# A change to a kernel

A Trainium2 kernel in raw Bass. Each change is traced through the code before it is run; then its result is given, and at the end why.

## The inputs

From the reference program:

~~~python
kernel_name = 'mk_decoder_preln_d4_seqx_r8_7ec63b'
~~~

The reference program's inputs, by name, type and shape:

~~~text
x: float32 [1, 1024, 128]
ctx_1024: float32 [1, 6404, 128]
mask_BxS2_bf1: bool [1, 6404]
mask_Bx1x1xS2_ik0: int32 [1, 1, 1, 6404]
L0_attn_W_Q: float32 [128, 128]
L0_attn_W_K: float32 [128, 128]
L0_attn_W_V: float32 [128, 128]
L0_attn_W_O: float32 [128, 128]
L0_xattn_Wq: float32 [128, 1024]
L0_xattn_bq: float32 [1024]
L0_xattn_Wk: float32 [128, 1024]
L0_xattn_bk: float32 [1024]
L0_xattn_Wv: float32 [128, 1024]
L0_xattn_bv: float32 [1024]
L0_xattn_Wo: float32 [1024, 128]
L0_xattn_bo: float32 [128]
L0_ffn_w1_w: float32 [512, 128]
L0_ffn_w1_s: float32 [512]
L0_ffn_w2_w: float32 [512, 128]
L0_ffn_w2_s: float32 [512]
L0_ffn_h1_w: float32 [512, 512]
L0_ffn_h1_s: float32 [512]
L0_ffn_h2_w: float32 [512, 512]
L0_ffn_h2_s: float32 [512]
L0_ffn_w3_w: float32 [128, 512]
L0_ffn_w3_s: float32 [128]
L1_attn_Wq: float32 [128, 1024]
L1_attn_bq: float32 [1024]
L1_attn_Wk: float32 [128, 1024]
L1_attn_bk: float32 [1024]
L1_attn_Wv: float32 [128, 1024]
L1_attn_bv: float32 [1024]
L1_attn_Wo: float32 [1024, 128]
L1_attn_bo: float32 [128]
L1_xattn_Wq: float32 [128, 128]
L1_xattn_Wkv: float32 [128, 256]
L1_ffn_W1: float32 [512, 128]
L1_ffn_b1: float32 [512]
L1_ffn_W2: float32 [128, 512]
L1_ffn_b2: float32 [128]
L2_attn_W_in: float32 [192, 128]
L2_attn_W_gate: float32 [192, 128]
L2_attn_conv_w: float32 [192, 1, 4]
L2_attn_conv_b: float32 [192]
L2_attn_W_out: float32 [128, 192]
L2_attn_rg_in_w: float32 [192, 192]
L2_attn_rg_in_b: float32 [192]
L2_attn_rg_gate_w: float32 [192, 192]
L2_attn_rg_gate_b: float32 [192]
L2_attn_forget_lambda: float32 [192]
L2_attn_mlp_gate_w: float32 [192, 128]
L2_attn_mlp_up_w: float32 [192, 128]
L2_attn_mlp_down_w: float32 [128, 192]
L2_attn_norm1_w: float32 [128]
L2_attn_norm2_w: float32 [128]
L2_xattn_Wq: float32 [128, 128]
L2_xattn_Wk: float32 [128, 128]
L2_xattn_Wv: float32 [128, 128]
L2_xattn_Wo: float32 [128, 128]
L2_ffn_sim_matrix: float32 [128, 16]
L2_ffn_gates: float32 [16]
L2_ffn_q_proj: float32 [16, 128, 128]
L2_ffn_k_proj: float32 [16, 128, 128]
L2_ffn_v_proj: float32 [16, 128, 128]
L2_ffn_o_proj: float32 [16, 128, 128]
L3_attn_W_Q: float32 [8, 16, 16]
L3_attn_W_K: float32 [8, 16, 16]
L3_attn_W_V: float32 [8, 16, 16]
L3_attn_W_G: float32 [128, 128]
L3_attn_W_O: float32 [128, 128]
L3_attn_gn_weight: float32 [128]
L3_attn_gn_bias: float32 [128]
L3_xattn_Wq: float32 [128, 128]
L3_xattn_bq: float32 [128]
L3_xattn_Wk: float32 [128, 128]
L3_xattn_bk: float32 [128]
L3_xattn_Wv: float32 [128, 128]
L3_xattn_bv: float32 [128]
L3_xattn_Wo: float32 [128, 128]
L3_xattn_bo: float32 [128]
L3_ffn_gate: float32 [128, 8]
L3_ffn_experts_w1: float32 [8, 128, 512]
L3_ffn_experts_w2: float32 [8, 512, 128]
L3_ffn_experts_w3: float32 [8, 128, 512]
~~~

## The kernel

This version passes the check below. Parts that the changes do not touch are left out, as marked.

~~~python
from contextlib import ExitStack
import math
import numpy as np
import concourse.bass as bass
from concourse import mybir
F32 = mybir.dt.float32
BF16 = mybir.dt.bfloat16
I32 = mybir.dt.int32
U32 = mybir.dt.uint32
ALU = mybir.AluOpType
ACT = mybir.ActivationFunctionType
AX = mybir.AxisListType.X
D = 128
S = 1024
HALF = 512
TOK_TILES = S // 128
CHUNK = 512
TPC = CHUNK // 128
# ... lines 19 to 25 left out
    def up(self):
        self.n += 1
        return self.sem, 1
# ... lines 29 to 31 left out
    def at(self, k):
        assert k > 0
        return self.sem, self.base + k
# ... lines 35 to 41 left out
        self.nc, self.ctx, self.semaphores, self.idle, self.tiles = nc, ctx, {}, [], 0
        self.ps = ctx.enter_context(nc.psum_tensor("ps", [128, 8, HALF], F32))
# ... lines 44 to 66 left out
def layer_norm(k, src, dst, tmp, center=True, weight=None, after=None):
    nc, ps, C = k.nc, k.ps, k.consts
# ... lines 69 to 88 left out
    def act():
        for h, sl in enumerate(HALVES):
            if center:
                nc.scalar.wait_ge(*centered.at(h + 1))
            elif after:
# ... lines 94 to 120 left out
    nc, ps = k.nc, k.ps
# ... lines 122 to 136 left out
        for half, sl in enumerate(HALVES):
# ... lines 138 to 148 left out
        for half, sl in enumerate(HALVES):
# ... lines 150 to 154 left out
        for half, sl in enumerate(HALVES):
# ... lines 156 to 160 left out
        for half, sl in enumerate(HALVES):
# ... lines 162 to 166 left out
        for half, sl in enumerate(HALVES):
# ... lines 168 to 170 left out
        for half, sl in enumerate(HALVES):
# ... lines 172 to 174 left out
        for half, sl in enumerate(HALVES):
# ... lines 176 to 179 left out
        for half, sl in enumerate(HALVES):
# ... lines 181 to 184 left out
        for half, sl in enumerate(HALVES):
# ... lines 186 to 191 left out
    nc, ps = k.nc, k.ps
# ... lines 193 to 217 left out
    nc, ps = k.nc, k.ps
# ... lines 219 to 235 left out
        for half, sl in enumerate(HALVES):
# ... lines 237 to 239 left out
        for half, sl in enumerate(HALVES):
# ... lines 241 to 245 left out
        for half, sl in enumerate(HALVES):
# ... lines 247 to 250 left out
        for half, sl in enumerate(HALVES):
# ... lines 252 to 256 left out
def recurrent_block(k, io, X, stack):
    nc, ps = k.nc, k.ps
# ... lines 259 to 295 left out
        for half, sl in enumerate(HALVES):
# ... lines 297 to 299 left out
        for half, sl in enumerate(HALVES):
# ... lines 301 to 303 left out
        for half, sl in enumerate(HALVES):
# ... lines 305 to 310 left out
        for half, sl in enumerate(HALVES):
# ... lines 312 to 315 left out
    def gates_act():
        for half, sl in enumerate(HALVES):
            for m in range(T):
                nc.scalar.wait_ge(*in_mm.at(2 * half + m + 1))
                nc.scalar.copy(u_pad[:, m, K - 1 + sl.start:K - 1 + sl.stop], ps[0:R, 4 + 2 * half + m, :]).then_inc(*u_in.up())
        for half, sl in enumerate(HALVES):
# ... lines 322 to 324 left out
        for half, sl in enumerate(HALVES):
# ... lines 326 to 328 left out
        for half, sl in enumerate(HALVES):
# ... lines 330 to 366 left out
        for half, sl in enumerate(HALVES):
# ... lines 368 to 371 left out
        for half, sl in enumerate(HALVES):
# ... lines 373 to 379 left out
        for half, sl in enumerate(HALVES):
# ... lines 381 to 383 left out
        for half, sl in enumerate(HALVES):
            for m in range(T):
                nc.tensor.matmul(ps[0:R, 2 * half + m, :], lhsT=m_up[:, m * R:(m + 1) * R], rhs=h[:, sl], start=True, stop=True).then_inc(*up_mm.up())
        for half, sl in enumerate(HALVES):
# ... lines 388 to 392 left out
        for half, sl in enumerate(HALVES):
# ... lines 394 to 397 left out
        for half, sl in enumerate(HALVES):
# ... lines 399 to 402 left out
        for half, sl in enumerate(HALVES):
            nc.vector.wait_ge(*down_mm.at(half + 1))
            nc.vector.tensor_tensor(x[:, sl], x[:, sl], ps[:, 4 + 2 * half, :], ALU.add).then_inc(*x_down.up())
        for half, sl in enumerate(HALVES):
# ... lines 407 to 411 left out
def transpose_back(k, src, dst, parts, after, bank):
    nc, ps = k.nc, k.ps
# ... lines 414 to 420 left out
    def act():
        for h, sl in enumerate(HALVES):
            nc.scalar.wait_ge(*turned.at(h + 1))
            nc.scalar.copy(dst[:, sl], ps[0:parts, bank + h, :]).then_inc(*restored.up())
# ... lines 425 to 442 left out
def ffn_experts(k, io, X, stack):
    nc, ps = k.nc, k.ps
# ... lines 445 to 447 left out
     down_mm, weighed, x_added, turned, restored) = k("weights", "expert_in0", "expert_in1", "numbered", "zeroed", "logits_mm", "logits_set", "topped", "step",
# ... lines 449 to 456 left out
    top, both = k.tile(stack, "top", [128, TOK_TILES, 8]), k.tile(stack, "both", [128, TOK_TILES, 2])
# ... lines 458 to 549 left out
    def experts_act():
        for e in range(E):
            for half, sl in enumerate(HALVES):
# ... lines 553 to 558 left out
                if e == 0:
                    nc.scalar.wait_ge(*turned.at(half + 1))
                    nc.scalar.copy(wT[:, sl], ps[0:E, 3, :]).then_inc(*restored.up())
# ... lines 562 to 579 left out
        for half, sl in enumerate(HALVES):
# ... lines 581 to 586 left out
def values_by_token(k, h, w, heads, dv, V, after):
    nc, ps = k.nc, k.ps
    value_mm, values = k("value_mm", "values")
    width = min(HALF, heads * dv)
    per, n = width // dv, heads * dv // width
    def pe():
        for mark in after:
            nc.tensor.wait_ge(*mark)
        for j in range(TOK_TILES):
            for c in range(n):
# ... lines 597 to 599 left out
                nc.tensor.matmul(ps[:, 4 + i % 4, 0:width], lhsT=h[:, j * 128:(j + 1) * 128], rhs=w[:, c * width:(c + 1) * width],
                                 start=True, stop=True).then_inc(*value_mm.up())
    def act():
        for j in range(TOK_TILES):
            for c in range(n):
                i = j * n + c
                nc.scalar.wait_ge(*value_mm.at(i + 1))
                nc.scalar.copy(V[:, j, c * per:(c + 1) * per, 0:dv], ps[:, 4 + i % 4, 0:width].rearrange("p (h d) -> p h d", d=dv)).then_inc(*values.up())
# ... lines 608 to 610 left out
def cosformer(k, io, X, stack):
    nc, ps = k.nc, k.ps
    P, d, PER = 8, 64, 12
    (arrived, table_in, made, table_mm, table_scaled, table_set, qk_mm, q_set, k_set, value_mm, value_set, scored, weighted, weighed, summed, acc_copied,
     sums_mm, sums_step, spread_mm, scaled, out_mm, x_added) = k(
        "weights", "table_in", "made", "table_mm", "table_scaled", "table_set", "qk_mm", "q_set", "k_set", "value_mm", "value_set", "scored", "weighted", "weighed",
# ... lines 617 to 632 left out
    N = P * PER
    def unit(n):
# ... lines 635 to 637 left out
    def constants():
# ... lines 639 to 652 left out
        for half, sl in enumerate(HALVES):
# ... lines 654 to 656 left out
        nc.scalar.copy(table[:], ps[:, 6:8, :].rearrange("p a n -> p (a n)")).then_inc(*table_scaled.up())
# ... lines 658 to 661 left out
    def pe():
# ... lines 663 to 671 left out
        def keys(p):
            b = 4
            if p:
                take(4, k_set.at(p + 1))
            else:
                b = 6
                nc.tensor.wait_ge(*table_scaled.at(1))
            for half, sl in enumerate(HALVES):
                mm = nc.tensor.matmul(ps[:, b + half, :], lhsT=wk[:, p * 128:(p + 1) * 128], rhs=h[:, sl], start=True, stop=True)
            mm.then_inc(*qk_mm.up())
        def values(i, b):
            c, j = i // 4, 2 * (i % 4)
            take(b, value_set.at(i + 1))
            for x in range(2):
                mm = nc.tensor.matmul(ps[:, b + x, :], lhsT=h[:, (j + x) * 128:(j + x + 1) * 128], rhs=wv[:, c * HALF:(c + 1) * HALF], start=True, stop=True)
            mm.then_inc(*value_mm.up())
        def scores(n):
            p, c, kt, q, width = unit(n)
# ... lines 690 to 697 left out
        def products(n):
            p, c, kt, q, width = unit(n)
# ... lines 700 to 704 left out
            if n == 0 or n == PER * P // 2:
                nc.tensor.wait_ge(*value_set.at(4 if n == 0 else 8))
# ... lines 707 to 734 left out
        keys(0)
        for i in range(4):
            values(i, 2 * (i % 2))
        for n in range(N):
# ... lines 739 to 744 left out
            if p + 1 < P and u == 5:
                keys(p + 1)
# ... lines 747 to 760 left out
    def act():
        def copy_out(p, c):
# ... lines 763 to 765 left out
            nc.scalar.copy(Ur[:, p % 2, c, :], ps[:, 6 + c, :]).then_inc(*acc_copied.up())
# ... lines 767 to 782 left out
    def pool():
        for n in range(N):
            p, c, kt, q, width = unit(n)
# ... lines 786 to 794 left out
    def dve():
        def values(i, b):
            c, j = i // 4, 2 * (i % 4)
            nc.vector.wait_ge(*value_mm.at(i + 1))
            sl = slice(c * HALF, (c + 1) * HALF)
            nc.vector.tensor_tensor(V[:, j:j + 2, sl], ps[:, b:b + 2, :], bv[:, sl].unsqueeze(1).to_broadcast([128, 2, HALF]), ALU.add).then_inc(*value_set.up())
# ... lines 801 to 825 left out
        for n in range(N):
            p, c, kt, q, width = unit(n)
# ... lines 828 to 854 left out
def retention(k, io, X, stack):
    nc, ps = k.nc, k.ps
    H, d = 8, 16
    (arrived, made, sets_ready, qk_mm, rotating, q_set, k_set, value_mm, value_set, swish_mm, swished, scored, taken_dve, taken_act, weighed, zeroed,
     out_copied, means_mm, centered, squares, squares_mm, rooted, inverted, normal, out_mm, x_added) = k(
        "weights", "made", "sets_ready", "qk_mm", "rotating", "q_set", "k_set", "value_mm", "value_set", "swish_mm", "swished", "scored", "taken_dve", "taken_act",
# ... lines 861 to 892 left out
    def project_pe():
        nc.tensor.wait_ge(*arrived.all())
        nc.tensor.wait_ge(*made.at(3))
        for half, sl in enumerate(HALVES):
# ... lines 897 to 900 left out
        for j in range(TOK_TILES):
            mm = nc.tensor.matmul(ps[:, 4 + j // 4, (j % 4) * 128:(j % 4 + 1) * 128], lhsT=h[:, j * 128:(j + 1) * 128], rhs=w["W_V"][:], start=True, stop=True)
            if j % 4 == 3:
                mm.then_inc(*value_mm.up())
        for half, sl in enumerate(HALVES):
# ... lines 906 to 908 left out
        for half, sl in enumerate(HALVES):
# ... lines 910 to 922 left out
    def project_act():
        nc.scalar.wait_ge(*made.at(3))
        for part in range(2):
            nc.scalar.wait_ge(*value_mm.at(part + 1))
            src = ps[:, 4 + part, :].rearrange("p (j a g r) -> p j a g r", a=4, g=2, r=d)
            for g in range(2):
                nc.scalar.copy(V[:, 4 * part:4 * part + 4, :, g, 16 * g:16 * g + 16], src[:, :, :, g, :]).then_inc(*value_set.up())
        for half, sl in enumerate(HALVES):
# ... lines 931 to 943 left out
    def pe():
        def scores(n):
# ... lines 946 to 949 left out
            elif n == 2:
                nc.tensor.wait_ge(*value_set.at(4))
# ... lines 952 to 990 left out
        for half, sl in enumerate(HALVES):
            nc.tensor.wait_ge(*normal.at(3 * half + 3))
            nc.tensor.matmul(ps[:, 2 * half, :], lhsT=w["W_O"][:], rhs=O[:, sl], start=True, stop=True).then_inc(*out_mm.up())
    def act():
        def copy_out(half):
            nc.scalar.wait_ge(*weighed.at((second if half == 0 else len(units)) // 2))
            nc.scalar.copy(O[:, HALVES[half]], ps[:, 6 + half, :]).then_inc(*out_copied.up())
# ... lines 998 to 1003 left out
        for n in range(len(units)):
            if not diagonal(n):
# ... lines 1006 to 1008 left out
                nc.scalar.copy(Pr[:, n % 8, :, 0:width(n)], ps[:, 2 * (n % 3):2 * (n % 3) + 2, 0:width(n)]).then_inc(*taken_act.up())
# ... lines 1010 to 1046 left out
        for half, sl in enumerate(HALVES):
# ... lines 1048 to 1053 left out
def softmax_heads(k, Q, K, values, dv, O, heads, causal, heads_in, stack):
    nc, ps = k.nc, k.ps
    scored, shaded, maxed, exp_done, inverse, turned, act_turned, dve_turned, multiplied, out_done, head_in = k(
        "scored", "shaded", "maxed", "exp_done", "inverse", "turned", "act_turned", "dve_turned", "multiplied", "out_done", "head_in")
    N, room = heads * TOK_TILES, Q.shape[1]
# ... lines 1059 to 1117 left out
    def act():
        for n in range(N + 2):
# ... lines 1120 to 1126 left out
            if n >= 2:
                copies(nc.scalar, nc.scalar.copy, True, n - 2, act_turned)
# ... lines 1129 to 1161 left out
        self.mine, self.at, self.but = (k.tile(stack, n, [128, 4]) for n in ("mine", "at", "but"))
# ... lines 1163 to 1189 left out
def causal_attention(k, io, X, stack):
    nc, ps = k.nc, k.ps
# ... lines 1192 to 1194 left out
    maxima_mm, reduced, negated, turned, rows_set, scored, exp_done, selected, weighed, out_copied, zeroed = k(
        "maxima_mm", "reduced", "negated", "turned", "rows_set", "scored", "exp_done", "selected", "weighed", "out_copied", "zeroed")
# ... lines 1197 to 1234 left out
    for b in range(8):
        ms = m_of[b + 1] if b < 7 else []
        n = len(s_of[b])
        for x in range(0, n, 2):
            if x < n - 2:
                plan += [("maxima", m) for m in ms[len(ms) * x // (n - 2):len(ms) * (x + 2) // (n - 2)]]
            elif b < 7:
# ... lines 1242 to 1252 left out
        for half, sl in enumerate(HALVES):
# ... lines 1254 to 1259 left out
        for half, sl in enumerate(HALVES):
# ... lines 1261 to 1273 left out
    def project_act():
        nc.scalar.wait_ge(*sets.ready.at(1))
        for half, sl in enumerate(HALVES):
            nc.scalar.wait_ge(*rotating.at(6 * half + 6))
            nc.scalar.copy(K16[:, sl], raw["k"][:, sl]).then_inc(*k16_set.up())
            for g in range(4):
                nc.scalar.wait_ge(*q_set.at(4 * half + g + 1))
                nc.scalar.copy(Q16[:, g, sl], Qz[:, g, sl]).then_inc(*q16_set.up())
# ... lines 1282 to 1287 left out
    def pe():
# ... lines 1289 to 1348 left out
        for u, (kind, n) in enumerate(plan):
            if kind == "maxima":
                maxima(n, u % 3)
            elif kind == "turn":
# ... lines 1353 to 1373 left out
        for half in range(2):
            nc.tensor.wait_ge(*scaled.at(half + 1))
            nc.tensor.matmul(ps[:, 4 + half, :], lhsT=w["W_O"][:], rhs=On[:, half, :], start=True, stop=True).then_inc(*out_mm.up())
    def act():
        def copy_out(b):
            nc.scalar.wait_ge(*weighed.at(last_unit[b] // 2 + 1))
            nc.scalar.copy(Oc[:, blocks[b][0], blocks[b][1], :], ps[:, 6 + b % 2, :]).then_inc(*out_copied.up())
# ... lines 1381 to 1396 left out
    def dve():
        for u, (kind, n) in enumerate(plan):
# ... lines 1399 to 1414 left out
            elif kind == "turn":
# ... lines 1416 to 1423 left out
        for half, sl in enumerate(HALVES):
# ... lines 1425 to 1431 left out
        for half, sl in enumerate(HALVES):
# ... lines 1433 to 1439 left out
def attention_of_experts(k, io, X, stack):
    nc, ps = k.nc, k.ps
# ... lines 1442 to 1567 left out
        for half in range(2):
# ... lines 1569 to 1578 left out
    def project_act():
# ... lines 1580 to 1583 left out
        for half in range(2):
            nc.scalar.wait_ge(*values_turned.at(half + 1))
            nc.scalar.copy(V[:, 4 * half:4 * half + 4, :], ps[:, 6 + half, :].rearrange("p (j d) -> p j d", d=D)).then_inc(*values.up())
# ... lines 1587 to 1615 left out
        for half, sl in enumerate(HALVES):
# ... lines 1617 to 1621 left out
def cross_1(k, io, X, stack):
    nc, ps, ctx = k.nc, k.ps, k.context
    scale = 1.0 / math.sqrt(D)
    (arrived, zeroed, turned_mm, turned, query_mm, query_out, absorbed_mm, query_set, query16_set, keys16_set, value_mm, value_set, maxima_mm, reduced, least,
     parts_step, rows_mm, rows_set, scored, exp_done, summed, weighed, sums_mm, sums_inverted, scaled, x_added) = k(
        "weights", "zeroed", "turned_mm", "turned", "query_mm", "query_out", "absorbed_mm", "query_set", "query16_set", "keys16_set", "value_mm", "value_set",
# ... lines 1628 to 1664 left out
        for half, sl in enumerate(HALVES):
# ... lines 1666 to 1668 left out
        for half, sl in enumerate(HALVES):
            nc.tensor.wait_ge(*query_out.at(half + 1))
            nc.tensor.matmul(ps[:, half, :], lhsT=wkT[:], rhs=q[:, sl], start=True, stop=True).then_inc(*absorbed_mm.up())
    def query_act():
        nc.scalar.wait_ge(*turned_mm.at(1))
        nc.scalar.copy(wkT[:], ps[:, 6, 0:128]).then_inc(*turned.up())
        for half, sl in enumerate(HALVES):
            nc.scalar.wait_ge(*query_mm.at(half + 1))
            nc.scalar.copy(q[:, sl], ps[:, 4 + half, :]).then_inc(*query_out.up())
        for half, sl in enumerate(HALVES):
            nc.scalar.wait_ge(*query_set.at(half + 1))
            nc.scalar.copy(Q16[:, sl], Q[:, sl]).then_inc(*query16_set.up())
    def query_dve():
        for half, sl in enumerate(HALVES):
# ... lines 1683 to 1687 left out
    def pe():
# ... lines 1689 to 1701 left out
        def values(f):
            if f >= 4:
                nc.tensor.wait_ge(*value_set.at(f - 3))
            for x, t in enumerate(groups[f]):
                mm = nc.tensor.matmul(ps[:, f % 4, x * 128:(x + 1) * 128], lhsT=ctx.t[:, t * 128:(t + 1) * 128], rhs=wv[:], start=True, stop=True)
            mm.then_inc(*value_mm.up())
# ... lines 1708 to 1753 left out
        taken[0] = taken[2] = value_set.at(len(groups))
# ... lines 1755 to 1772 left out
    def act():
        for f, g in enumerate(groups):
            nc.scalar.wait_ge(*value_mm.at(f + 1))
            nc.scalar.copy(V[:, g[0]:g[-1] + 1, :].rearrange("p t e -> p (t e)"), ps[:, f % 4, 0:len(g) * 128]).then_inc(*value_set.up())
        for n in range(2 * U):
            half, u = n // U, n % U
            if n == 0:
                nc.scalar.wait_ge(*rows_mm.at(1))
                nc.scalar.copy(Qa[:, 0, :], ps[:, 4, :]).then_inc(*rows_set.up())
# ... lines 1782 to 1788 left out
            if n == U - 2:
                nc.scalar.wait_ge(*rows_mm.at(2))
                nc.scalar.copy(Qa[:, 1, :], ps[:, 4, :]).then_inc(*rows_set.up())
# ... lines 1792 to 1820 left out
        for half in range(2):
# ... lines 1822 to 1824 left out
        for half, sl in enumerate(HALVES):
# ... lines 1826 to 1837 left out
class Context:
# ... lines 1839 to 1845 left out
        self.t = k.tile(stack, "ctx", [128, self.padded])
# ... lines 1847 to 1849 left out
    def tiles_in(self, c):
        return min(TPC, self.tiles - TPC * c)
    def keys_in(self, c):
        return min(CHUNK, self.n_keys - CHUNK * c)
class MaskedContext:
    def __init__(self, k, io, ctx):
        nc = k.nc
        self.k, self.ctx, self.stack, self.early = k, ctx, ExitStack(), ExitStack()
        mask, n, tiles = io["mask_BxS2_bf1"], ctx.n_keys, ctx.tiles
        full, rest = n // 128, n % 128
        self.spread_in, self.tiles_in, self.padded, self.kept, self.dropped, self.added, self.mean_set, self.replaced, self.step, self.counted, self.bias_set = k.keep(
# ... lines 1861 to 1870 left out
        nc.scalar.dma_start(raw[0:full, :], mask[0:full * 128].rearrange("(c n) -> c n", n=128)).then_inc(*self.tiles_in.dma())
        if rest:
            nc.scalar.dma_start(raw[full:full + 1, 0:rest], mask[full * 128:n].unsqueeze(0)).then_inc(*self.tiles_in.dma())
# ... lines 1874 to 1876 left out
    def count(self):
        k, nc, raw, by_tile, tiles = self.k, self.k.nc, self.raw, self.by_tile, self.n_tiles
        nc.vector.wait_ge(*self.tiles_in.all())
# ... lines 1880 to 1929 left out
    def left(self):
# ... lines 1931 to 1942 left out
        if some:
            self.k.barrier(self.spread_in, self.tiles_in)
        self.early.close()
def cross_0(k, io, X, stack):
    nc, ps, ctx = k.nc, k.ps, k.context
    P, C, KT, d = 8, ctx.chunks, ctx.tiles, 64
    N, LAG = P * C, C + 1
    scale = 1.0 / math.sqrt(d)
    k.masked.left()
    (weights, zeroed, constant_mm, constant_set, reduced, key_mm, value_mm, query_mm, maxima_mm, rows_mm, sums_mm, out_mm, key_set, key_copied, value_set,
     query_set, query_copied, rows_step, rows_set, sums_set, scored, exp_done, weighed, acc_copied, summed0, summed1, inverse_step, x_added) = k(
        "weights", "zeroed", "constant_mm", "constant_set", "reduced", "key_mm", "value_mm", "query_mm", "maxima_mm", "rows_mm", "sums_mm", "out_mm", "key_set",
        "key_copied", "value_set", "query_set", "query_copied", "rows_step", "rows_set", "sums_set", "scored", "exp_done", "weighed", "acc_copied",
# ... lines 1956 to 1964 left out
    Vc = k.tile(stack, "Vc", [128, 3, CHUNK])
# ... lines 1966 to 1981 left out
    for e in (nc.tensor, nc.scalar, nc.vector):
        e.wait_ge(*weights.all())
    def turns():
        for g in range(-1, N + LAG + 3):
            j = g - LAG
            yield g, j, (ctx.tiles_in(j % C) if 0 <= j < N else TPC)
    def leads(g):
        return LAG <= g < N - 1 and g % C == C - 1
    def maxima_at(g, s, steps):
        if not 0 <= g < N:
            return []
        if leads(g):
            return [[(g, 0), (g, 1)], [(g, 2), (g, 3), (g, 4)], [(g, 5), (g, 6), (g, 7)], [(g + 1, 0), (g + 1, 1)]][s]
        own = [(g, q) for q in range(2 if leads(g - 1) else 0, 8)]
        return own[len(own) * s // steps:len(own) * (s + 1) // steps]
    def taken_off(i, q):
        if i < C and q in by_act:
            return copied.at(len(by_act) * i + by_act.index(q) + 1)
        return reduced.at((8 - len(by_act)) * min(i, C) + (sum(x not in by_act for x in range(q + 1)) if i < C else 8 * (i - C) + q + 1))
    def others_at(g, s):
        return [(item, p) for item, p in (("queries", query_pair(g, s)), ("first_rows", pair_for(g, s, C, 1)), ("second_rows", pair_for(g, s, C, 2)),
                ("sums", pair_for(g, s, LAG + C, 1)), ("output", weighted_pair(g, s, LAG + C + 4, 1, LAG + C + 2, 2))) if p is not None]
    def maxima_bank(g, s, steps, unit):
# ... lines 2005 to 2011 stand in the diff
    def query_pair(g, s):
        return 0 if (g, s) == (-1, 1) else pair_for(g, s, -2, 1)
    def weighted_pair(g, s, turn, step, last_turn, last_step):
        if (g, s) == (last_turn + C * (P - 1), last_step):
            return P - 1
        p = pair_for(g, s, turn, step)
        return None if p == P - 1 else p
    def behind(g, s, steps):
        return [unit for unit in maxima_at(g, s, steps)[1:] if g >= LAG and maxima_bank(g, s, steps, unit) == 0]
    tile_turns = {KT * (j // C) + TPC * (j % C) + s: (g, s, steps) for g, j, steps in turns() for s in range(steps) if 0 <= j < N}
    dve_seeds = [(t, half) for t in range(P * KT) for half in range(2) if t == 0 or half == (0 if others_at(*tile_turns[t - 1][0:2]) else 1) or half == 0 and behind(*tile_turns[t - 1])]
    act_seeds = [(t, half) for t in range(P * KT) for half in range(2) if (t, half) not in dve_seeds]
    def seeded(t, half):
        return seeded_by_dve.at(dve_seeds.index((t, half)) + 1) if (t, half) in dve_seeds else seeded_by_act.at(act_seeds.index((t, half)) + 1)
    def seed(engine, copy, t, half, signal):
        p = t // KT
        if t:
            engine.wait_ge(*exp_done.at(2 * (t - 1) + half + 1))
        if t % KT == 0:
            engine.wait_ge(*rows_set.at(2 * p + 2))
        copy(ps[:, 2 * half:2 * half + 2, :], seeds[:, p % 2, half]).then_inc(*signal.up())
    def key_bank(i):
        return 6 if i < LAG else 4
    def pe():
        taken = {0: [], 2: [], 4: [], 6: []}
        def take_banks(b, *when_free):
            for mark in taken[b]:
                nc.tensor.wait_ge(*mark)
            taken[b] = when_free
        def maxima(g, s, steps, unit):
            (i, q), b = unit, maxima_bank(g, s, steps, unit)
            take_banks(b, taken_off(i, q))
            if q == 0:
                nc.tensor.wait_ge(*key_copied.at(i + 1))
                nc.tensor.wait_ge(*query_copied.at(i // C + 1))
            n = ctx.keys_in(i % C) if b == 4 else CHUNK
            for a in range(2):
                mm = nc.tensor.matmul(ps[:, b + a, 0:n], lhsT=Qb[head(a), i // C % 2, q * 128:(q + 1) * 128], rhs=Kb[head(a), i % 2, 0:n], start=True, stop=True)
            mm.then_inc(*maxima_mm.up())
        def scores(j, s, half):
            t, p = KT * (j // C) + TPC * (j % C) + s, j // C
            if s == 0 and half == 0:
                nc.tensor.wait_ge(*key_set.at(j + 1))
                if j % C == 0:
                    nc.tensor.wait_ge(*query_set.at(p + 1))
            nc.tensor.wait_ge(*seeded(t, half))
            taken[2 * half] = [exp_done.at(2 * t + half + 1)]
            sl = HALVES[half]
            for a in range(2):
                mm = nc.tensor.matmul(ps[:, 2 * half + a, :], lhsT=Kr[head(a), j % 16, s * 128:(s + 1) * 128], rhs=Q[head(a), p % 3, sl], start=False, stop=True, skip_group_check=True)
            mm.then_inc(*scored.up())
        def products(t):
            p, kt = t // KT, t % KT
            j = p * C + kt // TPC
            if kt == 0:
                if p:
                    nc.tensor.wait_ge(*acc_copied.at(p))
                else:
                    take_banks(6)
                    nc.tensor.wait_ge(*constant_set.at(1))
                for half in range(2):
                    nc.tensor.matmul(ps[:, 6 + half, :], lhsT=zero_row[:, 0:128], rhs=zero_row[:], start=True, stop=True, skip_group_check=True)
            if kt % TPC == 0:
                nc.tensor.wait_ge(*value_set.at(j + 1))
            for half in range(2):
                nc.tensor.wait_ge(*exp_done.at(2 * t + half + 1))
                for a in range(2):
# ... lines 2079 to 2096 stand in the diff
                    mm = nc.tensor.matmul(ps[:, 5, s * 128:(s + 1) * 128], lhsT=ctx.t[:, at:at + 128], rhs=wv[:, p * 128:(p + 1) * 128], start=True, stop=True)
                mm.then_inc(*value_mm.up())
        def queries(p):
            take_banks(4, query_set.at(p + 1))
            for half, sl in enumerate(HALVES):
                mm = nc.tensor.matmul(ps[:, 4 + half, :], lhsT=wq[:, p * 128:(p + 1) * 128], rhs=h[:, sl], start=True, stop=True)
            mm.then_inc(*query_mm.up())
        def rows(p, half):
            take_banks(4, rows_set.at(2 * p + half + 1))
            nc.tensor.wait_ge(*rows_step.at(p + 1))
            for a in range(2):
                for q in range(4):
                    mm = nc.tensor.matmul(ps[:, 4 + a, q * 128:(q + 1) * 128], lhsT=neg[:, 4 * half + q, a:a + 1].to_broadcast([128, 128]), rhs=k.consts.ident16[:], start=True, stop=True)
            mm.then_inc(*rows_mm.up())
        def sums(p):
            take_banks(4, sums_set.at(p + 1))
            nc.tensor.wait_ge(*summed0.at(KT * (p + 1)))
            nc.tensor.wait_ge(*summed1.at(KT * (p + 1)))
            for half, Ps in enumerate((Ps0, Ps1)):
                for a in range(2):
                    mm = nc.tensor.matmul(ps[head(a), 4 + half, :], lhsT=ones_f[:], rhs=Ps[:, p % 2, a, :], start=True, stop=True)
            mm.then_inc(*sums_mm.up())
        def output(p):
            take_banks(4, x_added.at(p + 1))
            nc.tensor.wait_ge(*inverse_step.at(p + 1 if p < P - 1 else p + 9))
            for half, sl in enumerate(HALVES):
                mm = nc.tensor.matmul(ps[:, 4 + half, :], lhsT=wo[:, p, :], rhs=Ur[:, sl], start=True, stop=True)
            mm.then_inc(*out_mm.up())
        def constant():
            nc.tensor.wait_ge(*zeroed.at(1))
            for t in range(P):
                mm = nc.tensor.matmul(ps[:, 7, 0:1], lhsT=wo[:, t, :], rhs=bv[:, t:t + 1], start=t == 0, stop=t == P - 1)
            mm.then_inc(*constant_mm.up())
        for g, j, steps in turns():
            for s in range(steps):
                if (g, s) == (-1, 1):
                    nc.tensor.wait_ge(*normed[0])
                    nc.tensor.wait_ge(*normed[1])
                if (g, s) == (-1, 2):
                    constant()
                t = KT * (j // C) + TPC * (j % C) + s
                items = maxima_at(g, s, steps)
                others = others_at(g, s)
                last = behind(g, s, steps)
                between = [q for q in items[1:] if q not in last]
                for q in items[:1]:
# ... lines 2143 to 2155 stand in the diff
                for item, p in others:
                    if item in ("first_rows", "second_rows"):
                        rows(p, ("first_rows", "second_rows").index(item))
                    else:
# ... lines 2160 to 2166 stand in the diff
    def act():
        def exponential(j, s, half):
            t = KT * (j // C) + TPC * (j % C) + s
            nc.scalar.wait_ge(*scored.at(2 * t + half + 1))
            if t >= 4:
                nc.scalar.wait_ge(*weighed.at(t - 3))
                if half:
                    nc.scalar.wait_ge(*summed1.at(t - 3))
                else:
                    nc.scalar.wait_ge(*summed0.at(t - 3))
            kt = t % KT
            nc.scalar.activation(Pr[:, t % 4, half].rearrange("p a n -> p (a n)"), ps[:, 2 * half:2 * half + 2, :].rearrange("p a n -> p (a n)"), ACT.Exp,
                                 bias=key_bias[:, kt:kt + 1]).then_inc(*exp_done.up())
        pair = ps[:, 4:6, :].rearrange("p a n -> p (a n)")
        for g, j, steps in turns():
            for s in range(steps):
                for i, q in maxima_at(g, s, steps) if g < C else ():
                    if q in by_act:
                        m, n, b = len(by_act) * g + by_act.index(q), ctx.keys_in(g), maxima_bank(g, s, steps, (i, q))
                        nc.scalar.wait_ge(*maxima_mm.at(8 * g + q + 1))
                        if m >= 4:
                            nc.scalar.wait_ge(*folded.at(m - 3))
                        nc.scalar.copy(moved[:, m % 4, :, 0:n], ps[:, b:b + 2, 0:n]).then_inc(*copied.up())
                if 0 <= j < N:
                    exponential(j, s, 0)
                    exponential(j, s, 1)
                p = query_pair(g, s)
                if p is not None:
                    nc.scalar.wait_ge(*query_mm.at(p + 1))
                    nc.scalar.wait_ge(*bias_scaled.at(1))
                    if p >= 3:
                        nc.scalar.wait_ge(*scored.at(2 * KT * (p - 2)))
                        nc.scalar.wait_ge(*query_copied.at(p - 2))
                    nc.scalar.activation(Q[:, p % 3, :], pair, ACT.Identity, bias=bq_scaled[:, p:p + 1], scale=scale).then_inc(*query_set.up())
                if s == 0 and g + 1 < N:
                    i = g + 1
                    nc.scalar.wait_ge(*key_mm.at(i + 1))
                    if i >= 16:
                        nc.scalar.wait_ge(*scored.at(2 * (KT * ((i - 16) // C) + min(KT, TPC * ((i - 16) % C + 1)))))
                    nc.scalar.activation(Kr[:, i % 16, :], ps[:, key_bank(i), :], ACT.Identity, bias=bk[:, i // C:i // C + 1]).then_inc(*key_set.up())
# ... lines 2207 to 2218 stand in the diff
                    if p:
                        nc.scalar.wait_ge(*out_mm.at(p))
                    nc.scalar.copy(Ur[:], ps[:, 6:8, :].rearrange("p a n -> p (a n)")).then_inc(*acc_copied.up())
                for half in range(2):
                    p = pair_for(g, s, C, 1 + half)
                    if p is not None:
                        nc.scalar.wait_ge(*rows_mm.at(2 * p + half + 1))
                        if p >= 2:
                            nc.scalar.wait_ge(*scored.at(2 * KT * (p - 1)))
                        nc.scalar.copy(seeds[:, p % 2, half], ps[:, 4:6, :]).then_inc(*rows_set.up())
                p = pair_for(g, s, LAG + C, 1)
                if p is not None:
                    nc.scalar.wait_ge(*sums_mm.at(p + 1))
# ... lines 2232 to 2237 stand in the diff
                        seed(nc.scalar, nc.scalar.copy, t + 1, half, seeded_by_act)
    def dve():
        nc.vector.memset(ones_f[:], 1.0)
        nc.vector.memset(zero_row[:], 0.0).then_inc(*zeroed.up())
        nc.vector.tensor_scalar(bq_scaled[:], bq[:], scale, None, ALU.mult).then_inc(*bias_scaled.up())
        nc.gpsimd.memset(red[:, 0], -3e38)
        nc.gpsimd.memset(kept[:], -3e38).then_inc(*folding.up())
        nc.vector.wait_ge(*folding.at(1))
        both = ps[:, 4:6, :]
        waiting = []
        def fold(g, q):
            m, n = len(by_act) * g + by_act.index(q), ctx.keys_in(g)
            nc.vector.wait_ge(*copied.at(m + 1))
            if g:
                nc.vector.wait_ge(*folded.at(m + 1 - len(by_act)))
            into = kept[:, by_act.index(q), :, 0:n]
            nc.vector.tensor_tensor(into, into, moved[:, m % 4, :, 0:n], ALU.max).then_inc(*folded.up())
        def inverse_by_token(p):
            nc.vector.wait_ge(*sums_in.dmas(p + 1))
            nc.vector.reciprocal(sums_by_token[:], sums_by_token[:]).then_inc(*inverted.up())
        def inverse(n):
            p, sl = P - 1, slice(n * 128, (n + 1) * 128)
            nc.vector.wait_ge(*sums_set.at(p + 1))
            nc.vector.reciprocal(over[:, sl], over[:, sl]).then_inc(*inverse_step.up())
        def largest(g, s, steps, unit):
            i, q = unit
# ... lines 2264 to 2271 left out
            b = maxima_bank(g, s, steps, unit)
# ... lines 2273 to 2278 left out
        for g, j, steps in turns():
            for s in range(steps):
                last = behind(g, s, steps)
# ... lines 2282 to 2287 left out
                p = weighted_pair(g, s, LAG + C + 4, 1, LAG + C + 2, 2)
# ... lines 2289 to 2298 left out
                t = KT * (j // C) + TPC * (j % C) + s
                if 0 <= j < N or (j == -1 and s == steps - 1):
                    for half in range(2):
                        after = t + 1 if j >= 0 else 0
                        if (after, half) in dve_seeds:
# ... lines 2304 to 2306 left out
                            elif half == 0 and last:
# ... lines 2308 to 2311 left out
                p = pair_for(g, s, LAG + C + 1, 3)
                if p is not None and p < P - 1:
                    inverse_by_token(p)
                for n in range(8):
                    if pair_for(g, s, LAG + C + (n + 2) // 4, (n + 2) % 4) == P - 1:
                        inverse(n)
                p = weighted_pair(g, s, LAG + C + 3, 1, LAG + C + 2, 1)
# ... lines 2319 to 2352 left out
    def pool():
        for g, j, steps in turns():
            for s in range(steps):
                if 0 <= j < N:
                    t = KT * (j // C) + TPC * (j % C) + s
                    into, src = Ps0[:, j // C % 2], Pr[:, t % 4, 0]
                    nc.gpsimd.wait_ge(*exp_done.at(2 * t + 1))
                    if t % KT == 0:
                        if t >= 2 * KT:
# ... lines 2362 to 2368 left out
                    if t % KT == 0:
                        if t >= 2 * KT:
# ... lines 2371 to 2429 left out
def small_prepare(k, A, X, Q, Kp, stack):
    nc, ps, ctx, io = k.nc, k.ps, k.context, A.io
    C, T = ctx.chunks, ctx.tiles
# ... lines 2433 to 2435 left out
    key_mm, kept, first_set, first_rest, second_set, second_rest, third_set, value_mm, value_out, valid_set, *key_stored = k(
        "key_mm", "kept", "first_set", "first_rest", "second_set", "second_rest", "third_set", "value_mm", "value_out", "valid_set", "key_stored0", "key_stored1", "key_stored2")
# ... lines 2438 to 2445 left out
    key_bank, value_bank = (lambda c: (6, 0)[c % 2]), (lambda c: (7, 1)[c % 2])
# ... lines 2447 to 2453 left out
    def pe():
        nc.tensor.wait_ge(*weights.all())
        for half, sl in enumerate(HALVES):
# ... lines 2457 to 2459 left out
        for c in range(C):
            if c >= 2:
                nc.tensor.wait_ge(*(kept if A.softmax else first_rest).at(c - 1))
            nc.tensor.matmul(ps[:, key_bank(c), :], lhsT=wk[:], rhs=ctx.t[:, c * CHUNK:(c + 1) * CHUNK], start=True, stop=True).then_inc(*key_mm.up())
            if c >= 2:
                nc.tensor.wait_ge(*value_out.at(c - 1))
            for s in range(ctx.tiles_in(c)):
                at = c * CHUNK + s * 128
                mm = nc.tensor.matmul(ps[:, value_bank(c), s * 128:(s + 1) * 128], lhsT=ctx.t[:, at:at + 128], rhs=wv[:], start=True, stop=True)
            mm.then_inc(*value_mm.up())
    def act():
        def second(c):
            nc.scalar.wait_ge(*first_rest.at(c + 1))
            nc.scalar.copy(parts[:, c % 3, 1], rest[:, c % 3]).then_inc(*second_set.up())
        for c in range(C):
            n = ctx.tiles_in(c)
# ... lines 2476 to 2478 left out
            nc.scalar.copy(parts[:, c % 3, 0], Kf[:, c % 3] if A.softmax else ps[:, key_bank(c), :]).then_inc(*first_set.up())
            nc.scalar.wait_ge(*value_mm.at(c + 1))
            nc.scalar.copy(A.V[:, c * TPC:c * TPC + n, :, 0:8], ps[:, value_bank(c), 0:n * 128].rearrange("p (j h d) -> p j h d", h=A.H, d=8)).then_inc(*value_out.up())
# ... lines 2482 to 2484 left out
    def dve():
# ... lines 2486 to 2500 left out
        def key_kept(c):
# ... lines 2502 to 2506 left out
            nc.vector.scalar_tensor_tensor(Kf[:, c % 3], ps[:, key_bank(c), :], bk[:, 0:1], keep[:, sl], ALU.add, ALU.mult).then_inc(*kept.up())
        def without_first(c):
# ... lines 2509 to 2512 left out
            nc.vector.tensor_tensor(rest[:, c % 3], Kf[:, c % 3] if A.softmax else ps[:, key_bank(c), :], parts[:, c % 3, 0], ALU.subtract).then_inc(*first_rest.up())
# ... lines 2514 to 2598 left out
        self.k, self.A, self.X, self.Oc, self.rows, self.last = k, A, X, Oc, 112, 7
# ... lines 2600 to 2650 left out
        v, ps = self.k.nc.vector, self.k.ps
# ... lines 2652 to 2656 left out
        v, X = self.k.nc.vector, self.X
        for half, sl in enumerate(HALVES):
# ... lines 2659 to 2674 left out
        for half, sl in enumerate(HALVES):
# ... lines 2676 to 2684 left out
        for half in range(2):
# ... lines 2686 to 2692 left out
def small_softmax(k, A, X, Q, Kp, stack):
    nc, ps, ctx = k.nc, k.ps, k.context
    P, C, KT = 8, ctx.chunks, ctx.tiles
    N, LAG = P * C, C + 1
    scored, exp_done, weighed, maxima_mm, reduced, copied, folded, moved_back, cleared, rows_step, rows_mm, rows_set, out_copied, out_stored0, out_stored1, zeroed = k(
        "scored", "exp_done", "weighed", "maxima_mm", "reduced", "maxima_copied", "maxima_folded", "moved_back", "cleared", "rows_step", "rows_mm", "rows_set",
        "out_copied", "out_stored0", "out_stored1", "zeroed")
# ... lines 2700 to 2709 left out
    def turns():
        for g in range(N + LAG + 1):
            j = g - LAG
            yield g, j, (ctx.tiles_in(j % C) if 0 <= j < N else TPC)
    def units(i):
        if i < LAG:
            return [(2 * q, 2, (4, 0, 2)[(8 * i + q) % 3]) for q in range(8)]
        sizes = (2, 1, 2, 1, 2, 1, 2, 1, 2, 1, 1) if (i - LAG) % 2 == 0 else (1, 2, 1, 2, 1, 2, 1, 2, 1, 2, 1)
        return [(sum(sizes[:u]), n, 4 if (u + i - LAG) % 2 == 0 else 7) for u, n in enumerate(sizes)]
    def unit_number(i, u):
        return 8 * i + u if i < LAG else 8 * LAG + 11 * (i - LAG) + u
# ... lines 2721 to 2730 left out
    def sp():
        small_rest(k, A, Q, Kp)
        out.sp_weights()
        for p in range(1, P):
            for mark in A.fetched(p - 1):
                nc.sync.wait_ge(*mark)
            if p >= 3:
                nc.sync.wait_ge(*scored.at(2 * KT * (p - 2)))
# ... lines 2739 to 2752 left out
        for half, sl in enumerate(HALVES):
# ... lines 2754 to 2756 left out
    def pe():
        taken = {0: None, 2: None, 4: None, 7: None}
        def take_banks(b, when_free):
            if taken[b]:
                nc.tensor.wait_ge(*taken[b])
            taken[b] = when_free
        def maxima(i, u):
            first, n, b = units(i)[u]
            p = i // C
            take_banks(b, taken_off(i, u))
# ... lines 2767 to 2771 left out
            keys = ctx.keys_in(i % C)
            at = (i % C) * CHUNK
            for item in range(first, first + n):
                q, a = item // 2, item % 2
                mm = nc.tensor.matmul(ps[:, b + item - first, 0:keys], lhsT=Q[head(a), p, q * 128:(q + 1) * 128], rhs=Kp[head(a), p % 3, at:at + keys], start=True, stop=True)
            mm.then_inc(*maxima_mm.up())
        def scores(j, s, half):
            p, kt = j // C, TPC * (j % C) + s
            t = KT * p + kt
            if kt == 0 and half == 0:
                nc.tensor.wait_ge(*rows_set.at(2 * p + 2))
            take_banks(2 * half, exp_done.at(2 * t + half + 1))
# ... lines 2784 to 2786 left out
        def products(t):
            p, kt = t // KT, t % KT
# ... lines 2789 to 2798 left out
        def rows(p):
            nc.tensor.wait_ge(*rows_step.at(3 * p + 3))
            take_banks(4, rows_set.at(2 * p + 2))
# ... lines 2802 to 2806 left out
        for g, j, steps in turns():
            for s in range(steps):
                t = KT * (j // C) + TPC * (j % C) + s
                items = maxima_at(g, s, steps)
                for u in items[:1]:
# ... lines 2812 to 2814 left out
                for u in items[1:2]:
# ... lines 2816 to 2818 left out
                for u in items[2:]:
# ... lines 2820 to 2826 left out
                if j >= 0 and 0 < t <= KT * P and (j < N or s == 0):
# ... lines 2828 to 2831 left out
    def act():
        def bring(g, u):
            first, n, b = units(g)[u]
            m, keys = act_number(g, u), ctx.keys_in(g % C)
# ... lines 2836 to 2838 left out
            nc.scalar.copy(moved[:, m % 4, 0:n, 0:keys], ps[:, b:b + n, 0:keys]).then_inc(*copied.up())
        for g, j, steps in turns():
            for s in range(steps):
                t = KT * (j // C) + TPC * (j % C) + s
                items = list(maxima_at(g, s, steps))
                ours = [u for u in items if g < N and u in act_units(g)]
                for half in range(2):
                    for u in ours:
                        if min(items.index(u), 1) == half:
# ... lines 2848 to 2854 left out
                if s == 1 and g % C == 0 and 0 < g <= N:
                    p = g // C - 1
                    nc.scalar.wait_ge(*rows_mm.at(p + 1))
                    for a in range(2):
                        at = 64 * a + 32
                        nc.scalar.copy(Q[at:at + 2, p, :], ps[at:at + 2, 4:6, :].rearrange("p a n -> p (a n)")).then_inc(*rows_set.up())
                if s == 0 and j > 0 and j % C == 0:
                    p = j // C - 1
                    nc.scalar.wait_ge(*weighed.at(KT * (p + 1)))
                    if p >= 2:
                        nc.scalar.wait_ge(*out_stored[p % 2].dmas(4 * (p // 2)))
                    nc.scalar.copy(Oc[:, p % 2, :], ps[:, 6, :]).then_inc(*out_copied.up())
    def dve():
        waiting = []
        def fold(g, u):
            first, n, b = units(g)[u]
            m, keys = act_number(g, u), ctx.keys_in(g % C)
# ... lines 2872 to 2874 left out
            into = kept[:, by_act.index(u), :, 0:keys]
            if g == 0:
                nc.vector.tensor_copy(into, moved[:, m % 4, 0:n, 0:keys]).then_inc(*folded.up())
            else:
                nc.vector.tensor_tensor(into, into, moved[:, m % 4, 0:n, 0:keys], ALU.max).then_inc(*folded.up())
# ... lines 2880 to 2925 left out
def small_sigmoid(k, A, X, Q, Kp, stack):
    nc, ps, ctx = k.nc, k.ps, k.context
    P, KT = 8, ctx.tiles
    T = P * KT
# ... lines 2930 to 2932 left out
    scored, sigmoid_done, weighed, out_copied, out_stored0, out_stored1, zeroed = k(
        "scored", "sigmoid_done", "weighed", "out_copied", "out_stored0", "out_stored1", "zeroed")
# ... lines 2935 to 2940 left out
    def sp():
        small_rest(k, A, Q, Kp)
        out.sp_weights()
        for p in range(1, P):
            for mark in A.fetched(p - 1):
                nc.sync.wait_ge(*mark)
            if p >= 3:
                nc.sync.wait_ge(*scored.at(unit_of(4 * KT * (p - 2) - 1) + 1))
# ... lines 2949 to 2961 left out
        for half, sl in enumerate(HALVES):
# ... lines 2963 to 2965 left out
    def pe():
        def scores(u):
            if u >= 2:
                nc.tensor.wait_ge(*sigmoid_done.at(u - 1))
            for i in range(first(u), min(first(u + 1), 4 * T)):
                t, half, a = i // 4, i // 2 % 2, i % 2
                p, kt = t // KT, t % KT
# ... lines 2973 to 2975 left out
                if i == 4 * TPC * A.early_chunks:
# ... lines 2977 to 2979 left out
        def products(t):
            p, kt = t // KT, t % KT
# ... lines 2982 to 3013 left out
    def dve():
        nc.vector.memset(zero_row[:], 0.0).then_inc(*zeroed.up())
        for p in range(P):
            nc.vector.wait_ge(*weighed.at(KT * (p + 1)))
# ... lines 3018 to 3070 left out
        X = k.load(ctx, x_in, "X", io["x"])
# ... lines 3072 to 3092 left out
def kernel(**inputs):
# ... lines 3094 to 3096 left out
    for name, a in inputs.items():
# ... lines 3098 to 3117 left out
    def program(counts):
        nc = bacc.Bacc("TRN2", target_bir_lowering=False, num_devices=1)
        io = {n: nc.dram_tensor(n + "_dram", a.shape, mybir.dt.from_np(a.dtype), kind="ExternalInput").ap()
              for n, a in arrays.items()}
# ... lines 3122 to 3127 left out
    r = run_bass_kernel_spmd(nc, [{n + "_dram": a for n, a in arrays.items()}], core_ids=[0])
# ... lines 3129 to 3162 left out
def layout(inputs):
# ... lines 3164 to 3175 left out
    return {n: np.ascontiguousarray(a) for n, a in out.items()}
~~~

## The check

Each version is built for the chip and then run in the instruction-level simulator with its race detector on. The run must end, and the outputs must be finite and agree with the reference within bounds. A version can fail by a data race, a semaphore race, a deadlock, NaN or inf, wrong values, a read of memory that it has not written, or a refusal by the build. The simulator fills memory that was never written with NaN and refuses most reads of bytes that still belong to an earlier tile.

## Change 1, to the kernel above

~~~diff
--- before.py
+++ after.py
@@ -2005,7 +2005,7 @@
         items = maxima_at(g, s, steps)
         if g < LAG:
             return (4, 0, 2)[(8 * g + unit[1]) % 3]
-        return 0 if unit == items[-1] and len(items) > 1 and (s == 0 or others_at(g, s) or len(items) > 2) else 4
+        return 0 if unit == items[-1] and len(items) > 1 and (s in (0, 2) or others_at(g, s) or len(items) > 2) else 4
     def pair_for(g, s, turn, step):
         p = (g - turn) // C
         return p if s == step and (g - turn) % C == 0 and 0 <= p < P else None
@@ -2079,18 +2079,14 @@
                     at = (kt % TPC) * 128 + 64 * a
                     mm = nc.tensor.matmul(ps[head(a), 6 + half, :], lhsT=Vc[:, j % 3, at:at + 64], rhs=Pr[:, t % 4, half, a, :], start=False, stop=True, skip_group_check=True)
             mm.then_inc(*weighed.up())
-        def keys(i, j):
-            if i < LAG:
-                take_banks(6, key_copied.at(i + 1))
-                if 0 <= j < N:
-                    take_banks(4, value_set.at(j + 1))
-            else:
-                take_banks(4, *([key_copied.at(i + 1)] if i < N else []), *([value_set.at(j + 1)] if 0 <= j < N else []))
+        def keys(i):
             if i < N:
+                take_banks(key_bank(i), key_copied.at(i + 1))
                 p, c = i // C, i % C
                 nc.tensor.matmul(ps[:, key_bank(i), :], lhsT=wk[:, p * 128:(p + 1) * 128], rhs=masked[:, c * CHUNK:(c + 1) * CHUNK], start=True, stop=True).then_inc(*key_mm.up())
         def values(j):
             if 0 <= j < N:
+                take_banks(4, value_set.at(j + 1))
                 p, c = j // C, j % C
                 for s in range(ctx.tiles_in(c)):
                     at = c * CHUNK + s * 128
@@ -2143,13 +2139,13 @@
                     maxima(g, s, steps, q)
                 if 0 <= j < N:
                     scores(j, s, 0)
-                if s == 0 or others or g < LAG:
+                if s in (0, 2) or others or g < LAG:
                     for q in between:
                         maxima(g, s, steps, q)
                 if 0 <= j < N:
                     scores(j, s, 1)
                 if s == 0:
-                    keys(g + 1, j + 1)
+                    keys(g + 1)
                 elif not others and g >= LAG:
                     for q in between:
                         maxima(g, s, steps, q)
@@ -2160,7 +2156,7 @@
                         {"queries": queries, "sums": sums, "output": output}[item](p)
                 for q in last:
                     maxima(g, s, steps, q)
-                if s == 0:
+                if s == 2:
                     values(j + 1)
                 if 0 <= j and 0 < t <= KT * P and (j < N or s == 0):
                     products(t - 1)
@@ -2207,12 +2203,6 @@
                     if i >= 2:
                         nc.scalar.wait_ge(*maxima_mm.at(8 * (i - 1)))
                     nc.scalar.activation(Kb[:, i % 2, :], ps[:, key_bank(i), :], ACT.Identity, bias=bk[:, i // C:i // C + 1]).then_inc(*key_copied.up())
-                if s == 0 and 0 <= j + 1 < N:
-                    n = 128 * ctx.tiles_in((j + 1) % C)
-                    nc.scalar.wait_ge(*value_mm.at(j + 2))
-                    if j + 1 >= 3:
-                        nc.scalar.wait_ge(*weighed.at(KT * ((j - 2) // C) + min(KT, TPC * ((j - 2) % C + 1))))
-                    nc.scalar.copy(Vc[:, (j + 1) % 3, 0:n], ps[:, 5, 0:n]).then_inc(*value_set.up())
                 p = pair_for(g, s, LAG + C, 0)
                 if p is not None:
                     nc.scalar.wait_ge(*weighed.at(KT * (p + 1)))
@@ -2232,6 +2222,12 @@
                     if p:
                         nc.scalar.wait_ge(*inverse_step.at(p))
                     nc.scalar.copy(over[:], pair).then_inc(*sums_set.up())
+                if s == 2 and 0 <= j + 1 < N:
+                    n = 128 * ctx.tiles_in((j + 1) % C)
+                    nc.scalar.wait_ge(*value_mm.at(j + 2))
+                    if j + 1 >= 3:
+                        nc.scalar.wait_ge(*weighed.at(KT * ((j - 2) // C) + min(KT, TPC * ((j - 2) % C + 1))))
+                    nc.scalar.copy(Vc[:, (j + 1) % 3, 0:n], ps[:, 5, 0:n]).then_inc(*value_set.up())
                 t = KT * (j // C) + TPC * (j % C) + s
                 for half in range(2):
                     if 0 <= j < N and (t + 1, half) in act_seeds:
~~~

### Trace

1. The diff, hunk by hunk.
   - `maxima_bank`: for `g >= LAG`, the last unit of a step goes to bank pair 0 also when `s` is 2, instead of pair 4. `behind`, `dve_seeds` and `act_seeds` derive from it.
   - `keys`/`values`: `keys(i)` takes only its own bank with `key_copied`. `values(j)` now takes pair 4 with `value_set` itself and writes bank 5.
   - PE loop, first place: the units in `between` are issued before `scores(j, s, 1)` also at `s == 2`. The call becomes `keys(g + 1)`. The `elif` below it is unchanged context.
   - PE loop, end: `values(j + 1)` moves from step 0 to step 2.
   - ACT: the copy of bank 5 into `Vc`, with its waits on `value_mm` and `weighed` and its increment of `value_set`, leaves the `s == 0` part.
   - ACT: the same five lines return under `s == 2`, after the sums copy and before the seeds.

2. Does step 2 exist in every turn? `turns()` gives `ctx.tiles_in(j % C)` steps, and the last chunk may be short. The passing code already needs a step 2 there: `second_rows` is `pair_for(g, s, C, 2)`, so g = C + pC and j = pC - 1, which for p >= 1 is a last chunk. `rows_set.at(2 * p + 2)` is awaited by the seeds, so without step 2 the base would stop. Every turn therefore has at least three steps, and `values(j + 1)` runs once per turn.

3. Are the values in time? `products` for chunk j+1 starts at step 1 of turn j+1 (`products(t - 1)`, kt % TPC == 0) and waits `value_set.at(j + 2)`. PE issues `values(j + 1)` at step 2 of turn j, and ACT copies at step 2 of turn j. For j = -1 the turn is g = C with 4 steps, and values(0) follows `second_rows`. ACT too copies the rows before the values in that step. The slot `(j + 1) % 3` keeps its `weighed` wait. This closes.

4. Bank pair 4 with the split takes. For i < LAG, j + 1 = g + 1 - LAG is negative, so the deleted inner `take_banks(4, value_set...)` never ran. For i >= LAG, `keys` at step 0 takes pair 4 and leaves `key_copied.at(i + 1)`. The next user of pair 4 waits for it. ACT reads that bank twice, `key_set` then `key_copied`, and ScalarE's queue is strict FIFO by the Trainium skill's TensorE page, so the later mark covers the first read. `values` at step 2 leaves `value_set.at(j + 1)` for the next user. With i = N no keys are written and no mark is needed. This closes.

5. The bank rule at s = 2. Ordinary turn with 8 units over 4 steps: items are `[(g,4),(g,5)]`. The first goes to pair 4, and the second now to pair 0. `behind` returns `[(g,5)]`, so `last = [(g,5)]` and `between = []`. PE issues (g,5) after `scores(j, 2, 0)`, where `taken[0]` holds `exp_done.at(2t + 1)`. `dve_seeds` gains `(t + 1, 0)` through `behind`, and the DVE branch `elif half == 0 and last:` exists for it; its body is left out. This has the form step 0 already has, since no entry of `others_at` uses step 0. Nothing in the printed lines fails here.

6. Is any unit issued twice at s = 2? The two places are:
   `if s in (0, 2) or others or g < LAG:` → all of `between`
   `elif not others and g >= LAG:` after `if s == 0:` → all of `between`
   Before, these were exclusive for `g >= LAG`: s = 0 took the first only, others took the first only, and the rest took the second. Now at s = 2 with no others and g >= LAG both run. For step 5's turns `between` is empty, so the repeat does nothing.

7. A turn where `between` is not empty at s = 2: `leads(g)`, that is `LAG <= g < N - 1 and g % C == C - 1`. With C >= 2 the first is g = 2C - 1, j = C - 2, a full chunk with 4 steps. At s = 2 the items are `[(g, 5), (g, 6), (g, 7)]`. The bank rule gives (g,7) pair 0, by `unit == items[-1]`, and pair 4 to the other two. So `last = [(g,7)]` and `between = [(g,6)]`. `others_at(g, 2)`: `second_rows` needs g % C == 0, and the final output needs g = LAG + C + 2 + C(P-1), beyond N. The remaining entries use step 1. So others is empty, and both places issue `maxima(g, 2, 4, (g,6))`.

8. What the duplicate does. With C = 4 as an example, LAG = 5, g = 7, j = 2, t = 10. Sums: `maxima_mm` stands at 8·7 + 6 = 62 after (7,5).
   - First (7,6): waits pair 4 free, writes banks 4 and 5, count 63.
   - `scores(2, 2, 1)`.
   - Second (7,6): `take_banks(4, ...)` waits on the reduction of (7,6), rewrites banks 4 and 5, count 64.
   - (7,7): `take_banks(0, ...)` waits `exp_done.at(21)`, writes banks 0 and 1, count 65.
   Could the second issue deadlock? It waits for DVE's reduction of (7,6), which the first issue's increment allows. PE has already issued both scores of tile 10. No cycle shows.

9. Who uses the count? ACT's printed form is `maxima_mm.at(8 * g + q + 1)`, and `Kb` is released with `maxima_mm.at(8 * (i - 1))`, so the scheme is one increment per unit, eight per chunk. The wait inside `largest` is among left-out lines, but DVE must follow the same numbering to pass before. For (7,7) that is 64, now met by the repeated (7,6).

10. The consequence. DVE may reduce `ps` banks 0 and 1 for (7,7) when the matmul writing them has not been issued or is running: PE's (7,7) still waits `exp_done.at(21)` and increments only to 65. Nothing makes the read follow that write. DVE then seeds banks 0 and 1 for tile 11 (`copy(ps[:, 2 * half:2 * half + 2, :], ...)` after `exp_done.at(21)`), which is also the mark that releases PE's (7,7) write, so two writers meet in the same banks unordered. The Trainium skill's PSUM page calls TensorE writing while VectorE accesses the same bank and quadrant a collision. From then on the count stays one ahead, so every later maxima wait is met one unit early.

11. Is it a semaphore race instead? All `maxima_mm` increments come from PE matmuls, which complete in program order, so the values are deterministic. The fault is the missing order on memory.

12. Weighing. The move of the values closes by steps 2 to 4. The duplicated (g,6) in leading turns is certain for C >= 2 and is met in the first leading turn. It leaves the (g,7) access in banks 0 and 1 unordered between PE and DVE. Wrong maxima would follow later and might even be harmless to the softmax, but the race detector meets the unordered access first. The forecast is a data race.

Verdict before the run: it fails with a data race (chance of passing: 5 in 100).

### Result

The version failed with a data race.

~~~text
PsumBankConflict: PSUM bank conflict (core 0): DVE READ(ps) and the earlier Activation READ(ps) both use PSUM bank 0, partitions 0-31, and nothing orders them: the earlier instruction is Activation instruction #393 and engine DVE is only synchronized with Activation instructions through #392.
Prior Instruction I-11773 : ACT Activation wait:S[sums_inverted_20]>=45 out=[dt.float32@Pr_72_set+4096:[[8192, 128], [1, 1024]]] in=[dt.float32@ps_set:[[4096, 128], [1, 1024]], dt.float32@key_bias_14_set+46:[[51, 128], [1, 1]], 1, 0] func=ActivationFunctionType.Exp  update:S[out_copied_20]++1
Current Instruction I-16532 : DVE TensorReduce wait:S[q_set_20]>=216 out=[dt.float32@red_77_set+402:[[416, 128], [13, 2]]] in=[dt.float32@ps_set:[[4096, 128], [512, 2], [1, 260]]] op=AluOpType.max axis=AxisListType.X  update:S[weights_20]++1
~~~

## Trying a fix

Steps 6 to 10 found this: (25,6) is issued twice. With C = 13, `red` offset 402 and 260 columns name unit (25,7); `key_bias` offset 46 names tile 46, half 0. The repair must issue `between` once, keeping the place the change added.

~~~diff
--- before.py
+++ after.py
@@ -2147,5 +2147,5 @@
                 if s == 0:
                     keys(g + 1)
-                elif not others and g >= LAG:
+                elif s != 2 and not others and g >= LAG:
                     for q in between:
                         maxima(g, s, steps, q)
~~~

Each unit is issued once again, so `maxima_mm` advances eight per chunk. The wait for (25,7) then needs the matmul that itself waited for `exp_done.at(93)`, and the read of banks 0 and 1 is ordered. The remaining risk lies in ordinary turns at step 2, where (g,5) now uses pair 0 and the left-out DVE branch must hold the seeding until it is reduced. Its existing use at step 0 makes passing likely. Chance of passing: 85 in 100.

The patched version passed the check.

The pass confirms that the second issue of `between` at step 2 was the fault; it was not run on a chip. The patch cures it, adds no order and gives up no part of the change. It also bears out the use of pair 0 for (g,5) in ordinary turns, though the DVE branch behind it stays left out. Taking 2 out of `if s in (0, 2) or others or g < LAG:` would also leave one issue, but would undo a line of the change; no run tried it.

## Why change 1 failed

By the message and the Trainium skill's PSUM page, two engines on one bank and quadrant need an order, reads included. Here that order runs from ACT's Exp through PE's matmul to DVE's reduce, and holds only while each `maxima_mm` value stands for one unit. In the passing kernel the two branches that issue `between` excluded each other for `g >= LAG`, so each unit brought one increment.

A chip could be harmed: that page measured ScalarE and VectorE reads colliding and returning wrong data, and DVE could take scores for maxima.

The trace in hindsight. Steps 6 to 9 decided it: the double issue and the count met one unit early.

Step 12: "unordered between PE and DVE" misses the reported pair, which is DVE's reduce against ACT's Exp of the same banks; step 10 likewise names only PE and DVE as the clashing engines. The missing order is the same one.

Step 10: "the count stays one ahead" is false. Every leading turn adds one more: with C = 13 these are g = 25, 38, 51, 64, 77, 90, six ahead by the end.

Step 8's C = 4 was an example; the run has C = 13. Step 9 leaned on the left-out wait in `largest`; the 216 in the message fits its numbering if the semaphore's base is 8, since unit (25,7) is number 208. The seed clash was not reported by any run; the patched version lacks the extra increment behind it.

To carry over. When a condition on one branch of a loop is widened, check every other branch that issues the same items for the newly admitted case; a unit issued twice shifts the semaphore count that later waits rely on.
